# A change to a kernel

A Trainium2 kernel in raw Bass. Each change is traced through the code before it is run; then its result is given, and at the end why.

## The reference

~~~python
import numpy as np
import jax
import jax.numpy as jnp
def _softmax(x, axis=-1):
    return jax.nn.softmax(x, axis=axis)
def _gelu(x):
    return jax.nn.gelu(x, approximate=True)
def _silu(x):
    return jax.nn.silu(x)
def _sigmoid(x):
    return jax.nn.sigmoid(x)
def _layernorm(x, axis=-1, eps=1e-05):
    m = jnp.mean(x, axis=axis, keepdims=True)
    v = jnp.var(x, axis=axis, keepdims=True)
    return (x - m) / jnp.sqrt(v + eps)
def _scatter_add(tgt, idx, src, axis=0):
    return tgt.at[idx].add(src)
def _segment_sum(src, seg, n):
    return jax.ops.segment_sum(src, seg, n)
kernel_name = 'mk_rec_standalone_d1_rec_r8_242de6'
def setup_inputs(seed: int=0):
    np.random.seed(seed)
    _w = jnp.asarray
    def _rec_inputs():
        import jax
        import jax.numpy as jnp
        _rk = jax.random.key(seed)
        r_x = -0.000718957 + 1.00057 * jax.random.normal(jax.random.fold_in(_rk, 1), (512, 40, 32), jnp.float32)
        return r_x
    r_x = _rec_inputs()
    def _L0_rec_setup():
        import jax, jax.numpy as jnp
        import numpy as np
        B, F0, D = (256, 40, 32)
        LAYER0, LAYER1 = (128, 128)
        key = jax.random.key(seed)
        k1, k2, k3 = jax.random.split(key, 3)
        x = jax.random.normal(k1, (B, F0, D), dtype=jnp.float32)
        W0 = jax.random.normal(k2, (F0, F0, LAYER0), dtype=jnp.float32) * 0.05
        b0 = jnp.zeros((LAYER0,), dtype=jnp.float32)
        W1 = jax.random.normal(k3, (F0, LAYER0 // 2, LAYER1), dtype=jnp.float32) * 0.05
        b1 = jnp.zeros((LAYER1,), dtype=jnp.float32)
        return {'x': x, 'W0': W0, 'b0': b0, 'W1': W1, 'b1': b1}
    _L0_rec_all = _L0_rec_setup()
    _L0_rec_in = {k: v for k, v in _L0_rec_all.items() if k in ('W0', 'b0', 'W1', 'b1')}
    del _L0_rec_all
    return {'r_x': r_x, 'L0_rec_W0': _L0_rec_in['W0'], 'L0_rec_b0': _L0_rec_in['b0'], 'L0_rec_W1': _L0_rec_in['W1'], 'L0_rec_b1': _L0_rec_in['b1']}
def reference(r_x, L0_rec_W0, L0_rec_b0, L0_rec_W1, L0_rec_b1):
    import jax
    import jax.numpy as jnp
    def _L0_rec_ref(x, W0, b0, W1, b1):
        import jax, jax.numpy as jnp
        import numpy as np
        B, F0, D = (256, 40, 32)
        LAYER0, LAYER1 = (128, 128)
        h0 = jax.nn.relu(jnp.einsum('bid,bjd,ijs->bsd', x, x, W0) + b0[None, :, None])
        half = LAYER0 // 2
        next_hidden, direct0 = (h0[:, :half, :], h0[:, half:, :])
        direct1 = jax.nn.relu(jnp.einsum('bid,bjd,ijs->bsd', x, next_hidden, W1) + b1[None, :, None])
        result = jnp.concatenate([direct0, direct1], axis=1)
        return jnp.sum(result, axis=-1)
    y = _L0_rec_ref(r_x, L0_rec_W0, L0_rec_b0, L0_rec_W1, L0_rec_b1)
    return y
_drawn_inputs = setup_inputs
def setup_inputs(seed=0):
    import zlib
    import numpy as np
    out = dict(_drawn_inputs(seed))
    spreads = {'L0_rec_b0': (0.0, 0.312), 'L0_rec_b1': (0.0, 0.1)}
    factors = {}
    for name, (base, spread) in spreads.items():
        noise = np.random.default_rng([zlib.crc32(name.encode()), seed]).standard_normal(out[name].shape)
        drawn = base * np.exp(spread * noise) if base else spread * noise
        out[name] = jnp.asarray(drawn.astype(out[name].dtype))
    for name, factor in factors.items():
        out[name] = (out[name] * factor).astype(out[name].dtype)
    return out
~~~

## The kernel

This version passes the check below.

~~~python
from contextlib import ExitStack
import numpy as np
import concourse.bass as bass
from concourse import mybir
B, F, D = 512, 40, 32
S0, S1 = 128, 128
HALF = S0 // 2
N = B * D
NC = 512
CHUNKS = N // NC
BC = NC // D
ROT = 128 // F
K0 = ROT * F
T0 = (F // 2 + 1) // ROT
K1 = 128
T1 = F * HALF // K1
GROUPS = 4
FG = F // GROUPS
TG = T1 // GROUPS
FR = 16
FSTEP = 8
POOL, DVE, NATIVE = "pool", "dve", "native"
LAG = 3
SLOTS = 7
RING = 3
def _a(i, mode):
    return [(0, 0, tuple(t for t in (2 * i, 2 * i + 1) if t < T0), mode)]
def _s(u, mode_a, mode_b):
    return [(1, 0, (u, TG + u), mode_a), (1, 2, (2 * TG + u, 3 * TG + u), mode_b)]
STEPS0 = [_a(i, DVE) for i in range(4)]
STEPS1 = [_s(u, POOL, POOL) for u in range(TG)]
FIRST = [_a(i, NATIVE) for i in range(4)]
FULL = [STEPS0[0], STEPS1[0], STEPS0[1], STEPS1[1], STEPS0[2],
        STEPS1[2], STEPS0[3], STEPS1[3], STEPS1[4]]
LAST = STEPS1
PHASES = {"first": FIRST, "full": FULL, "last": LAST}
WAYS = (POOL, DVE, NATIVE)
LAYER0_END = 1 + max(k for k, p in enumerate(x for step in FULL for x in step) if p[0] == 0)
def pairs(phase):
    return [p for step in PHASES[phase] for p in step]
def counted(phase, k, ways):
    return sum(p[3] in ways for p in pairs(phase)[:k])
def done(c, phase, k, ways=WAYS):
    if phase == "first":
        return counted(phase, k, ways)
    return counted("full", 99, ways) * c + (counted("first", 99, ways) + counted(phase, k, ways))
def step_start(phase, s):
    return sum(len(x) for x in PHASES[phase][:s])
def slot(u, phase, k):
    return k % SLOTS if phase == "first" else (4 + 14 * (1 + u) + k) % SLOTS
def sel_tables():
    rot = np.zeros((128, T0, 128), np.float32)
    rep = np.zeros((128, TG, 128), np.float32)
    for q in range(T0):
        for p in range(K0):
            f = (p // ROT + ROT * q + p % ROT) % F
            g = f // FG
            for half in range(2):
                rot[32 * g + 2 * (f - FSTEP * g) + half, q, p] = 1
    for g in range(GROUPS):
        for u in range(TG):
            for p in range(K1):
                f = 2 * (TG * g + u) + p // HALF
                for half in range(2):
                    rep[32 * g + 2 * (f - FSTEP * g) + half, u, p] = 1
    p = np.arange(128)
    flags = np.stack([p % 2 == 1, p % ROT > 0, p % ROT < ROT - 1], 1).astype(np.float32)
    return np.concatenate([rot, rep], 1), flags
def build(nc, xT, w0_ij, w0_ji, w1, b0, b1, sel_dram, flags_dram, yT):
    f32, f32r = mybir.dt.float32, mybir.dt.float32r
    ALU, ACT = mybir.AluOpType, mybir.ActivationFunctionType
    T = T0 + T1
    NSEL = T0 + TG
    with ExitStack() as ctx:
        def sb(name, shape, dt=f32):
            return ctx.enter_context(nc.sbuf_tensor(name, shape, dt))
        def sem(name):
            return ctx.enter_context(nc.semaphore(name))
        w_in = sb("w_in", [128, T, S0])
        w0_back = sb("w0_back", [128, T0, S0])
        w = sb("w", [128, T0, S0])
        w_hi = sb("w_hi", [128, T, S0], f32r)
        w_lo = sb("w_lo", [128, T, S0], f32r)
        sel_in = sb("sel_in", [128, NSEL, 128])
        sel = sb("sel", [128, NSEL, 128], f32r)
        flags = sb("flags", [128, 3])
        bias0 = sb("bias0", [128, 1])
        bias0h = sb("bias0h", [128, 1])
        bias1 = sb("bias1", [128, 1])
        x_rows = sb("x_rows", [128, RING, NC])
        x_cut = sb("x_cut", [128, NC], f32r)
        x_half = sb("x_half", [128, RING, NC], f32r)
        x_left = sb("x_left", [128, RING, NC])
        h = sb("h", [128, RING, NC])
        direct0 = sb("direct0", [128, RING, NC])
        direct1 = sb("direct1", [128, RING, NC])
        prod = sb("prod", [128, SLOTS, 2, NC])
        prod_hi = sb("prod_hi", [128, SLOTS, 2, NC], f32r)
        prod_lo = sb("prod_lo", [128, SLOTS, 2, NC], f32r)
        y0 = sb("y0", [128, B])
        y1 = sb("y1", [128, B])
        bc1 = ctx.enter_context(nc.psum_tensor("bc1", [128, GROUPS, NC], f32))
        bc0 = ctx.enter_context(nc.psum_tensor("bc0", [128, 2, NC], f32))
        acc0 = ctx.enter_context(nc.psum_tensor("acc0", [128, NC], f32))
        acc1 = ctx.enter_context(nc.psum_tensor("acc1", [128, NC], f32))
        sel_loaded = sem("sel_loaded")
        w0_loaded, w1_loaded, bias_loaded = sem("w0_loaded"), sem("w1_loaded"), sem("bias_loaded")
        x_rows_loaded = [sem(f"x_rows_loaded{i}") for i in range(RING)]
        x_left_loaded = [sem(f"x_left_loaded{i}") for i in range(RING)]
        sel_ready = sem("sel_ready")
        w0_summed, w0_hi_ready, w0_ready = sem("w0_summed"), sem("w0_hi_ready"), sem("w0_ready")
        w1_hi_ready, w1_ready = sem("w1_hi_ready"), sem("w1_ready")
        x_cut_ready = sem("x_cut_ready")
        x_half_ready = sem("x_half_ready")
        bc_ready = sem("bc_ready")
        prod_ready = sem("prod_ready")
        hi_ready = sem("hi_ready")
        lo_ready = sem("lo_ready")
        dve_lo_ready = sem("dve_lo_ready")
        pair_done = sem("pair_done")
        h_ready = sem("h_ready")
        direct0_ready = sem("direct0_ready")
        direct1_ready = sem("direct1_ready")
        y_ready = sem("y_ready")
        y_stored = sem("y_stored")
        block = ctx.enter_context(nc.Block())
        def weight(t):
            return w[:K0, t, :] if t < T0 else w_in[:, t, :]
        def chunks(engine, chunk):
            chunk(-1, -2, 0, "first")
            chunk(0, -1, 0, "full")
            loops = (CHUNKS - 2) // RING - 1
            with engine.Fori(0, loops) as it:
                for u in range(RING):
                    chunk(it * RING + (1 + u), u, it, "full")
            for c in range(1 + RING * loops, CHUNKS - 1):
                chunk(c, (c - 1) % RING, (c - 1) // RING, "full")
            chunk(CHUNKS - 1, (CHUNKS - 2) % RING, (CHUNKS - 2) // RING, "last")
        def ring(u, ahead=0):
            return (1 + u + ahead) % RING
        def filling(u, it, ahead):
            return it + ((1 + u + ahead) // RING + 1)
        @block.sync
        def _(sp):
            def load_chunk(c, i):
                x_of = xT[:, bass.ds(c * NC, NC)].unsqueeze(1)
                for g in range(GROUPS):
                    sp.dma_start(x_rows[32 * g:32 * g + 32, i, :],
                                 x_of[FSTEP * g:FSTEP * g + FR].broadcast_to([FR, 2, NC])).then_inc(x_rows_loaded[i], 16)
                sp.dma_start(x_left[:K0, i, :], x_of.broadcast_to([F, ROT, NC])).then_inc(x_left_loaded[i], 16)
            sp.dma_start(sel_in[:], sel_dram).then_inc(sel_loaded, 16)
            load_chunk(0, 0)
            load_chunk(1, 1)
            load_chunk(2, 2)
            def refill(c, i):
                sp.wait_ge(x_half_ready, c - (RING - 1))
                sp.wait_ge(prod_ready, done(c - (RING + 1), "full", 14))
                load_chunk(c, i)
            loops = (CHUNKS - RING - 1) // RING
            refill(RING, 0)
            with sp.Fori(0, loops) as it:
                for u in range(RING):
                    refill(it * RING + (RING + 1 + u), (1 + u) % RING)
            for c in range(RING + 1 + RING * loops, CHUNKS):
                refill(c, c % RING)
            sp.wait_ge(y_ready, 1)
            sp.dma_start(yT[:HALF, :], y0[HALF:, :]).then_inc(y_stored, 16)
            sp.dma_start(yT[HALF:, :], y1[:]).then_inc(y_stored, 16)
            sp.wait_ge(y_stored, 32)
        @block.gpsimd
        def _(pool):
            def halve(c, i):
                pool.wait_ge(x_cut_ready, c + 1)
                nc.gpsimd.tensor_tensor(x_half[:, i, :], x_rows[:, i, :], x_cut[:].bitcast(f32),
                                        ALU.subtract).then_inc(x_half_ready, 1)
            halve(0, 0)
            halve(1, 1)
            def chunk(c, u, it, phase):
                for k, (layer, bank, tiles, mode) in enumerate(pairs(phase)):
                    if mode == POOL:
                        s, rows, nt = slot(u, phase, k), K0 if layer == 0 else K1, len(tiles)
                        pool.wait_ge(hi_ready, done(c, phase, k + 1, (POOL, DVE)))
                        nc.gpsimd.tensor_tensor(prod_lo[:rows, s, :nt, :], prod[:rows, s, :nt, :],
                                                prod_hi[:rows, s, :nt, :].bitcast(f32),
                                                ALU.subtract).then_inc(lo_ready, 1)
                    if phase == "full" and k == X_AT and not (isinstance(c, int) and c + 2 >= CHUNKS):
                        pool.wait_ge(bc_ready, done(c, phase, k))
                        halve(c + 2, ring(u, 2))
            chunks(pool, chunk)
        @block.scalar
        def _(act):
            act.dma_start(w_in[:K0, :T0, :], w0_ij).then_inc(w0_loaded, 16)
            act.dma_start(w0_back[:K0], w0_ji).then_inc(w0_loaded, 16)
            act.dma_start(flags[:], flags_dram).then_inc(bias_loaded, 16)
            act.dma_start(bias0[:], b0).then_inc(bias_loaded, 16)
            act.dma_start(bias0h[:HALF], b0[:HALF]).then_inc(bias_loaded, 16)
            act.dma_start(bias0h[HALF:], b0[:HALF]).then_inc(bias_loaded, 16)
            act.dma_start(bias1[:], b1).then_inc(bias_loaded, 16)
            act.dma_start(w_in[:, T0:, :], w1).then_inc(w1_loaded, 16)
            def cut(c, i, times):
                act.wait_ge(x_rows_loaded[i], times * (16 * GROUPS))
                if not isinstance(c, int) or c > 0:
                    act.wait_ge(x_half_ready, c)
                nc.scalar.activation(x_cut[:], x_rows[:, i, :], ACT.Copy, scale=flags[:, 0:1]).then_inc(x_cut_ready, 1)
            act.wait_ge(bias_loaded, 80)
            cut(0, 0, 1)
            act.wait_ge(sel_loaded, 16)
            nc.scalar.copy(sel[:], sel_in[:]).then_inc(sel_ready, 1)
            act.wait_ge(w0_summed, 1)
            nc.scalar.copy(w_hi[:K0, :T0, :], w[:K0, :, :]).then_inc(w0_hi_ready, 1)
            cut(1, 1, 1)
            def read_acc0(c, u):
                if isinstance(c, int) and c == 0:
                    act.wait_ge(pair_done, done(-1, "first", len(pairs("first"))))
                else:
                    act.wait_ge(pair_done, done(c - 1, "full", LAYER0_END))
                i = ring(u)
                nc.scalar.activation(h[:HALF, i, :], acc0[:HALF, :], ACT.Relu, bias=bias0h[:HALF])
                nc.scalar.activation(h[HALF:, i, :], acc0[:HALF, :], ACT.Relu, bias=bias0h[HALF:]).then_inc(h_ready, 1)
                nc.scalar.activation(direct0[HALF:, i, :], acc0[HALF:, :], ACT.Relu, bias=bias0[HALF:]).then_inc(direct0_ready, 1)
            def read_acc1(c, u, phase="full", k=14):
                act.wait_ge(pair_done, done(c, phase, k))
                nc.scalar.activation(direct1[:, ring(u), :], acc1[:], ACT.Relu, bias=bias1[:]).then_inc(direct1_ready, 1)
            def chunk(c, u, it, phase):
                for k, (layer, bank, tiles, mode) in enumerate(pairs(phase)):
                    if phase != "first" and k == (1 if phase == "full" else 0):
                        read_acc0(c, u)
                    if mode != NATIVE:
                        s, rows, nt = slot(u, phase, k), K0 if layer == 0 else K1, len(tiles)
                        act.wait_ge(prod_ready, done(c, phase, k + 1))
                        of = bc0[:rows, :nt, :] if mode == DVE else prod[:rows, s, :nt, :]
                        nc.scalar.copy(prod_hi[:rows, s, :nt, :], of).then_inc(hi_ready, 1)
                    if phase != "first" and k == ACC1_AT and not (isinstance(c, int) and c == 0):
                        read_acc1(c - 1, u - 1)
                    if phase == "full" and k == X_AT and not (isinstance(c, int) and c + 2 >= CHUNKS):
                        cut(c + 2, ring(u, 2), filling(u, it, 2))
                if phase == "first":
                    act.wait_ge(w1_loaded, 16)
                    nc.scalar.copy(w_hi[:, T0:, :], w_in[:, T0:, :]).then_inc(w1_hi_ready, 1)
                if phase == "last":
                    read_acc1(c, u, "last", 10)
            chunks(act, chunk)
        @block.vector
        def _(dve):
            dve.wait_ge(w0_loaded, 32)
            dve.wait_ge(bias_loaded, 80)
            for t, flag in ((0, 1), (T0 - 1, 2)):
                nc.vector.scalar_tensor_tensor(w[:K0, t, :], w0_back[:K0, t, :], flags[:K0, flag:flag + 1],
                                               w_in[:K0, t, :], ALU.mult, ALU.add)
            nc.vector.tensor_tensor(w[:K0, 1:T0 - 1, :], w_in[:K0, 1:T0 - 1, :], w0_back[:K0, 1:T0 - 1, :],
                                    ALU.add).then_inc(w0_summed, 1)
            dve.wait_ge(w0_hi_ready, 1)
            nc.vector.tensor_tensor(w_lo[:K0, :T0, :], w[:K0, :, :], w_hi[:K0, :T0, :].bitcast(f32),
                                    ALU.subtract).then_inc(w0_ready, 1)
            def reduce0(c, i):
                dve.wait_ge(direct0_ready, c + 1)
                nc.vector.tensor_reduce(y0[HALF:, bass.ds(c * BC, BC)],
                                        direct0[HALF:, i, :].rearrange("p (b d) -> p b d", d=D),
                                        mybir.AxisListType.X, ALU.add)
            def reduce1(c, i):
                dve.wait_ge(direct1_ready, c + 1)
                return nc.vector.tensor_reduce(y1[:, bass.ds(c * BC, BC)],
                                               direct1[:, i, :].rearrange("p (b d) -> p b d", d=D),
                                               mybir.AxisListType.X, ALU.add)
            def low(c, u, phase, k):
                layer, bank, tiles, mode = pairs(phase)[k]
                s, rows, nt = slot(u, phase, k), K0 if layer == 0 else K1, len(tiles)
                dve.wait_ge(hi_ready, done(c, phase, k + 1, (POOL, DVE)))
                nc.vector.tensor_tensor(prod_lo[:rows, s, :nt, :], bc0[:rows, :nt, :],
                                        prod_hi[:rows, s, :nt, :].bitcast(f32), ALU.subtract).then_inc(dve_lo_ready, 1)
            def chunk(c, u, it, phase):
                owed = None
                for k, (layer, bank, tiles, mode) in enumerate(pairs(phase)):
                    s, rows, nt = slot(u, phase, k), K0 if layer == 0 else K1, len(tiles)
                    dve.wait_ge(bc_ready, done(c, phase, k + 1))
                    if layer == 0:
                        if tiles[0] == 0:
                            i = ring(u, 1)
                            dve.wait_ge(x_left_loaded[i], filling(u, it, 1) * 16)
                        i = ring(u, 1)
                        fixed, moving = x_left, bc0
                    else:
                        if tiles[0] == 0:
                            dve.wait_ge(h_ready, c + 1)
                        i = ring(u)
                        fixed, moving = h, bc1
                    if phase != "first" and not (isinstance(c, int) and c == 0 and 4 + k < SLOTS):
                        dve.wait_ge(pair_done, done(c, phase, k) - (SLOTS - 1))
                    other = fixed[:rows, i, :].unsqueeze(1).broadcast_to([rows, nt, NC])
                    to = bc0[:rows, :nt, :] if mode == DVE else prod[:rows, s, :nt, :]
                    nc.vector.tensor_tensor(to, moving[:rows, bank:bank + nt, :], other,
                                            ALU.mult).then_inc(prod_ready, 1)
                    if owed is not None and k == owed + LOW_LAG:
                        low(c, u, phase, owed)
                        owed = None
                    if mode == DVE:
                        owed = k
                    if phase == "full" and k == 0:
                        low(c, u, phase, owed)
                        owed = None
                    if phase != "first" and k == REDUCE_AT:
                        reduce0(c, ring(u))
                        if not (isinstance(c, int) and c == 0):
                            reduce1(c - 1, ring(u, -1))
                if owed is not None:
                    low(c, u, phase, owed)
                if phase == "first":
                    dve.wait_ge(w1_hi_ready, 1)
                    nc.vector.tensor_tensor(w_lo[:, T0:, :], w_in[:, T0:, :], w_hi[:, T0:, :].bitcast(f32),
                                            ALU.subtract).then_inc(w1_ready, 1)
                if phase == "last":
                    reduce1(c, ring(u)).then_inc(y_ready, 1)
            chunks(dve, chunk)
        @block.tensor
        def _(pe):
            def broadcast(c, u, phase, st):
                k = step_start(phase, st)
                layer = PHASES[phase][st][0][0]
                tiles = PHASES[phase][st][0][2]
                if layer == 0:
                    if tiles[0] == 0:
                        pe.wait_ge(x_half_ready, c + 2)
                    i = ring(u, 1)
                    if phase == "first":
                        if k:
                            pe.wait_ge(prod_ready, k)
                    elif isinstance(c, int) and c == 0 and tiles[0] == 0:
                        pe.wait_ge(prod_ready, done(-1, "first", 4))
                    else:
                        pe.wait_ge(dve_lo_ready, done(c, phase, k, (DVE,)))
                    for e, t in enumerate(tiles):
                        last = nc.tensor.matmul(bc0[:K0, e, :], sel[:, t, :K0], x_half[:, i, :], start=True, stop=True)
                    last.then_inc(bc_ready, 1)
                else:
                    i = ring(u)
                    if not (isinstance(c, int) and c == 0 and tiles[0] == 0):
                        pe.wait_ge(prod_ready, prev_of_layer(c, phase, st, 1))
                    for g in range(GROUPS):
                        r = slice(32 * g, 32 * g + 32)
                        last = nc.tensor.matmul(bc1[:, g, :], sel[r, T0 + tiles[0], :], x_half[r, i, :],
                                                start=True, stop=True)
                        if g % 2:
                            last.then_inc(bc_ready, 1)
            def prev_of_layer(c, phase, st, layer):
                for p in range(st - 1, -1, -1):
                    if PHASES[phase][p][0][0] == layer:
                        return done(c, phase, step_start(phase, p) + len(PHASES[phase][p]))
                if isinstance(c, int) and c == 0:
                    return done(-1, "first", 4)
                for p in range(8, -1, -1):
                    if FULL[p][0][0] == layer:
                        return done(c - 1, "full", step_start("full", p) + len(FULL[p]))
            def contract(c, u, phase, st):
                k0 = step_start(phase, st)
                for k, (layer, bank, tiles, mode) in enumerate(PHASES[phase][st], k0):
                    s, rows = slot(u, phase, k), K0 if layer == 0 else K1
                    acc = acc1 if layer else acc0
                    first, final = tiles[0] == 0, tiles[-1] == (T0 if layer == 0 else T1) - 1
                    if first and layer == 0 and phase == "first":
                        pe.wait_ge(w0_ready, 1)
                    if first and layer == 1 and isinstance(c, int) and c == 0:
                        pe.wait_ge(w1_ready, 1)
                    if first and layer == 0 and phase != "first":
                        pe.wait_ge(direct0_ready, c + 1)
                    if first and layer == 1 and not (isinstance(c, int) and c == 0):
                        pe.wait_ge(direct1_ready, c)
                    at = 0 if layer == 0 else T0
                    if mode == NATIVE:
                        pe.wait_ge(prod_ready, done(c, phase, k + 1))
                        for e, t in enumerate(tiles):
                            last = nc.tensor.matmul(acc[:], weight(at + t), prod[:rows, s, e, :],
                                                    start=(first and e == 0), stop=(final and e == len(tiles) - 1))
                    else:
                        pe.wait_ge(hi_ready, done(c, phase, k + 1, (POOL, DVE)))
                        for e, t in enumerate(tiles):
                            nc.tensor.matmul(acc[:], w_hi[:rows, at + t, :], prod_hi[:rows, s, e, :],
                                             start=(first and e == 0), stop=False)
                            nc.tensor.matmul(acc[:], w_lo[:rows, at + t, :], prod_hi[:rows, s, e, :],
                                             start=False, stop=False)
                        if mode == POOL:
                            pe.wait_ge(lo_ready, done(c, phase, k + 1, (POOL,)))
                        else:
                            pe.wait_ge(dve_lo_ready, done(c, phase, k + 1, (DVE,)))
                        for e, t in enumerate(tiles):
                            last = nc.tensor.matmul(acc[:], w_hi[:rows, at + t, :], prod_lo[:rows, s, e, :],
                                                    start=False, stop=(final and e == len(tiles) - 1))
                    last.then_inc(pair_done, 1)
            pe.wait_ge(sel_ready, 1)
            for st in range(LAG):
                broadcast(-1, -2, "first", st)
            def chunk(c, u, it, phase):
                steps = PHASES[phase]
                for st in range(len(steps)):
                    ahead = st + LAG
                    if ahead < len(steps):
                        broadcast(c, u, phase, ahead)
                    elif phase != "last":
                        last_next = isinstance(c, int) and c + 1 == CHUNKS - 1
                        broadcast(c + 1, u + 1, "last" if last_next else "full", ahead - len(steps))
                    contract(c, u, phase, st)
            chunks(pe, chunk)
X_AT = 8
ACC1_AT = 3
REDUCE_AT = 6
LOW_LAG = 2
def kernel(r_x, L0_rec_W0, L0_rec_b0, L0_rec_W1, L0_rec_b1):
    import concourse.bacc as bacc
    from concourse.bass_utils import run_bass_kernel_spmd
    f32 = mybir.dt.float32
    x = np.asarray(r_x)
    w0 = np.asarray(L0_rec_W0)
    w1 = np.asarray(L0_rec_W1)
    p, q = np.ogrid[:K0, :T0]
    i = p // ROT + 0 * q
    j = (i + ROT * q + p % ROT) % F
    sel, flags = sel_tables()
    arrays = {
        "x_dram": np.ascontiguousarray(x.transpose(1, 0, 2).reshape(F, N)),
        "w0_ij_dram": np.ascontiguousarray(w0[i, j]),
        "w0_ji_dram": np.ascontiguousarray(w0[j, i]),
        "w1_dram": np.ascontiguousarray(w1.reshape(T1, K1, S1).transpose(1, 0, 2)),
        "b0_dram": np.asarray(L0_rec_b0).reshape(S0, 1),
        "b1_dram": np.asarray(L0_rec_b1).reshape(S1, 1),
        "sel_dram": sel,
        "flags_dram": flags,
    }
    nc = bacc.Bacc("TRN2", target_bir_lowering=False, num_devices=1)
    d = {k: nc.dram_tensor(k, v.shape, f32, kind="ExternalInput").ap() for k, v in arrays.items()}
    y = nc.dram_tensor("y_dram", (S0 - HALF + S1, B), f32, kind="ExternalOutput").ap()
    build(nc, d["x_dram"], d["w0_ij_dram"], d["w0_ji_dram"], d["w1_dram"], d["b0_dram"],
          d["b1_dram"], d["sel_dram"], d["flags_dram"], y)
    r = run_bass_kernel_spmd(nc, [arrays], core_ids=[0])
    return np.ascontiguousarray(r.results[0]["y_dram"].T)
~~~

## The check

Each version is built for the chip and then run in the instruction-level simulator with its race detector on. The run must end, and the outputs must be finite and agree with the reference within bounds. A version can fail by a data race, a semaphore race, a deadlock, NaN or inf, wrong values, a read of memory that it has not written, or a refusal by the build. The simulator fills memory that was never written with NaN and refuses most reads of bytes that still belong to an earlier tile.

## Change 1, to the kernel above

~~~diff
--- before.py
+++ after.py
@@ -20,8 +20,9 @@
 FR = 16
 FSTEP = 8
 POOL, DVE, NATIVE = "pool", "dve", "native"
-LAG = 3
-SLOTS = 7
+LAG = 4
+PROD_SLOTS = 5
+SLOTS = {0: 2, 1: 6}
 RING = 3
 def _a(i, mode):
     return [(0, 0, tuple(t for t in (2 * i, 2 * i + 1) if t < T0), mode)]
@@ -46,8 +47,21 @@
     return counted("full", 99, ways) * c + (counted("first", 99, ways) + counted(phase, k, ways))
 def step_start(phase, s):
     return sum(len(x) for x in PHASES[phase][:s])
-def slot(u, phase, k):
-    return k % SLOTS if phase == "first" else (4 + 14 * (1 + u) + k) % SLOTS
+def of_layer(phase, layer):
+    return [k for k, p in enumerate(pairs(phase)) if p[0] == layer]
+def slot(u, phase, k, slots):
+    layer = pairs(phase)[k][0]
+    at = of_layer(phase, layer)
+    return ((1 + u) % RING * len(of_layer("full", layer)) + at.index(k)) % slots
+def earlier(c, phase, k, n):
+    layer = pairs(phase)[k][0]
+    here, full = of_layer(phase, layer), of_layer("full", layer)
+    at = here.index(k) - n
+    if at >= 0:
+        return done(c, phase, here[at] + 1)
+    if isinstance(c, int) and c <= 0:
+        return None
+    return done(c - 1, "full", full[at] + 1)
 def sel_tables():
     rot = np.zeros((128, T0, 128), np.float32)
     rep = np.zeros((128, TG, 128), np.float32)
@@ -94,9 +108,9 @@
         h = sb("h", [128, RING, NC])
         direct0 = sb("direct0", [128, RING, NC])
         direct1 = sb("direct1", [128, RING, NC])
-        prod = sb("prod", [128, SLOTS, 2, NC])
-        prod_hi = sb("prod_hi", [128, SLOTS, 2, NC], f32r)
-        prod_lo = sb("prod_lo", [128, SLOTS, 2, NC], f32r)
+        prod = sb("prod", [128, PROD_SLOTS, 2, NC])
+        prod_hi = [sb(f"prod_hi{i}", [128, SLOTS[i], 2, NC], f32r) for i in (0, 1)]
+        prod_lo = [sb(f"prod_lo{i}", [128, SLOTS[i], 2, NC], f32r) for i in (0, 1)]
         y0 = sb("y0", [128, B])
         y1 = sb("y1", [128, B])
         bc1 = ctx.enter_context(nc.psum_tensor("bc1", [128, GROUPS, NC], f32))
@@ -178,10 +192,11 @@
             def chunk(c, u, it, phase):
                 for k, (layer, bank, tiles, mode) in enumerate(pairs(phase)):
                     if mode == POOL:
-                        s, rows, nt = slot(u, phase, k), K0 if layer == 0 else K1, len(tiles)
+                        s, rows, nt = slot(u, phase, k, SLOTS[layer]), K0 if layer == 0 else K1, len(tiles)
                         pool.wait_ge(hi_ready, done(c, phase, k + 1, (POOL, DVE)))
-                        nc.gpsimd.tensor_tensor(prod_lo[:rows, s, :nt, :], prod[:rows, s, :nt, :],
-                                                prod_hi[:rows, s, :nt, :].bitcast(f32),
+                        p = slot(u, phase, k, PROD_SLOTS)
+                        nc.gpsimd.tensor_tensor(prod_lo[layer][:rows, s, :nt, :], prod[:rows, p, :nt, :],
+                                                prod_hi[layer][:rows, s, :nt, :].bitcast(f32),
                                                 ALU.subtract).then_inc(lo_ready, 1)
                     if phase == "full" and k == X_AT and not (isinstance(c, int) and c + 2 >= CHUNKS):
                         pool.wait_ge(bc_ready, done(c, phase, k))
@@ -226,10 +241,13 @@
                     if phase != "first" and k == (1 if phase == "full" else 0):
                         read_acc0(c, u)
                     if mode != NATIVE:
-                        s, rows, nt = slot(u, phase, k), K0 if layer == 0 else K1, len(tiles)
+                        s, rows, nt = slot(u, phase, k, SLOTS[layer]), K0 if layer == 0 else K1, len(tiles)
                         act.wait_ge(prod_ready, done(c, phase, k + 1))
-                        of = bc0[:rows, :nt, :] if mode == DVE else prod[:rows, s, :nt, :]
-                        nc.scalar.copy(prod_hi[:rows, s, :nt, :], of).then_inc(hi_ready, 1)
+                        last = earlier(c, phase, k, SLOTS[layer])
+                        if last is not None:
+                            act.wait_ge(pair_done, last)
+                        of = bc0[:rows, :nt, :] if mode == DVE else prod[:rows, slot(u, phase, k, PROD_SLOTS), :nt, :]
+                        nc.scalar.copy(prod_hi[layer][:rows, s, :nt, :], of).then_inc(hi_ready, 1)
                     if phase != "first" and k == ACC1_AT and not (isinstance(c, int) and c == 0):
                         read_acc1(c - 1, u - 1)
                     if phase == "full" and k == X_AT and not (isinstance(c, int) and c + 2 >= CHUNKS):
@@ -264,14 +282,14 @@
                                                mybir.AxisListType.X, ALU.add)
             def low(c, u, phase, k):
                 layer, bank, tiles, mode = pairs(phase)[k]
-                s, rows, nt = slot(u, phase, k), K0 if layer == 0 else K1, len(tiles)
+                s, rows, nt = slot(u, phase, k, SLOTS[layer]), K0 if layer == 0 else K1, len(tiles)
                 dve.wait_ge(hi_ready, done(c, phase, k + 1, (POOL, DVE)))
-                nc.vector.tensor_tensor(prod_lo[:rows, s, :nt, :], bc0[:rows, :nt, :],
-                                        prod_hi[:rows, s, :nt, :].bitcast(f32), ALU.subtract).then_inc(dve_lo_ready, 1)
+                nc.vector.tensor_tensor(prod_lo[layer][:rows, s, :nt, :], bc0[:rows, :nt, :],
+                                        prod_hi[layer][:rows, s, :nt, :].bitcast(f32), ALU.subtract).then_inc(dve_lo_ready, 1)
             def chunk(c, u, it, phase):
                 owed = None
                 for k, (layer, bank, tiles, mode) in enumerate(pairs(phase)):
-                    s, rows, nt = slot(u, phase, k), K0 if layer == 0 else K1, len(tiles)
+                    s, rows, nt = slot(u, phase, k, SLOTS[layer]), K0 if layer == 0 else K1, len(tiles)
                     dve.wait_ge(bc_ready, done(c, phase, k + 1))
                     if layer == 0:
                         if tiles[0] == 0:
@@ -284,10 +302,13 @@
                             dve.wait_ge(h_ready, c + 1)
                         i = ring(u)
                         fixed, moving = h, bc1
-                    if phase != "first" and not (isinstance(c, int) and c == 0 and 4 + k < SLOTS):
-                        dve.wait_ge(pair_done, done(c, phase, k) - (SLOTS - 1))
+                    p = slot(u, phase, k, PROD_SLOTS)
+                    if layer == 1:
+                        at = of_layer(phase, 1).index(k)
+                        if not (isinstance(c, int) and c == 0 and at < PROD_SLOTS):
+                            dve.wait_ge(lo_ready, done(c, phase, k + 1, (POOL,)) - PROD_SLOTS)
                     other = fixed[:rows, i, :].unsqueeze(1).broadcast_to([rows, nt, NC])
-                    to = bc0[:rows, :nt, :] if mode == DVE else prod[:rows, s, :nt, :]
+                    to = bc0[:rows, :nt, :] if mode == DVE else prod[:rows, p, :nt, :]
                     nc.vector.tensor_tensor(to, moving[:rows, bank:bank + nt, :], other,
                                             ALU.mult).then_inc(prod_ready, 1)
                     if owed is not None and k == owed + LOW_LAG:
@@ -353,7 +374,8 @@
             def contract(c, u, phase, st):
                 k0 = step_start(phase, st)
                 for k, (layer, bank, tiles, mode) in enumerate(PHASES[phase][st], k0):
-                    s, rows = slot(u, phase, k), K0 if layer == 0 else K1
+                    s, rows = slot(u, phase, k, SLOTS[layer]), K0 if layer == 0 else K1
+                    p = slot(u, phase, k, PROD_SLOTS)
                     acc = acc1 if layer else acc0
                     first, final = tiles[0] == 0, tiles[-1] == (T0 if layer == 0 else T1) - 1
                     if first and layer == 0 and phase == "first":
@@ -368,21 +390,21 @@
                     if mode == NATIVE:
                         pe.wait_ge(prod_ready, done(c, phase, k + 1))
                         for e, t in enumerate(tiles):
-                            last = nc.tensor.matmul(acc[:], weight(at + t), prod[:rows, s, e, :],
+                            last = nc.tensor.matmul(acc[:], weight(at + t), prod[:rows, p, e, :],
                                                     start=(first and e == 0), stop=(final and e == len(tiles) - 1))
                     else:
                         pe.wait_ge(hi_ready, done(c, phase, k + 1, (POOL, DVE)))
                         for e, t in enumerate(tiles):
-                            nc.tensor.matmul(acc[:], w_hi[:rows, at + t, :], prod_hi[:rows, s, e, :],
+                            nc.tensor.matmul(acc[:], w_hi[:rows, at + t, :], prod_hi[layer][:rows, s, e, :],
                                              start=(first and e == 0), stop=False)
-                            nc.tensor.matmul(acc[:], w_lo[:rows, at + t, :], prod_hi[:rows, s, e, :],
+                            nc.tensor.matmul(acc[:], w_lo[:rows, at + t, :], prod_hi[layer][:rows, s, e, :],
                                              start=False, stop=False)
                         if mode == POOL:
                             pe.wait_ge(lo_ready, done(c, phase, k + 1, (POOL,)))
                         else:
                             pe.wait_ge(dve_lo_ready, done(c, phase, k + 1, (DVE,)))
                         for e, t in enumerate(tiles):
-                            last = nc.tensor.matmul(acc[:], w_hi[:rows, at + t, :], prod_lo[:rows, s, e, :],
+                            last = nc.tensor.matmul(acc[:], w_hi[:rows, at + t, :], prod_lo[layer][:rows, s, e, :],
                                                     start=False, stop=(final and e == len(tiles) - 1))
                     last.then_inc(pair_done, 1)
             pe.wait_ge(sel_ready, 1)
~~~

### Trace

1. Hunks in order.
- Constants: `LAG` 3 to 4; `SLOTS` becomes `{0: 2, 1: 6}`; `PROD_SLOTS = 5` is new.
- `slot` now counts within a layer; `of_layer` and `earlier` are new.
- `prod` has 5 slots; `prod_hi` and `prod_lo` become lists of two tensors (2 and 6 slots).
- Pool: new indices for `prod`, `prod_hi`, `prod_lo`.
- ACT: new indices plus `act.wait_ge(pair_done, last)` before the copy into `prod_hi`.
- DVE `low` and multiply: new indices; the wait on `pair_done` is removed and a wait on `lo_ready` for layer 1 takes its place.
- PE `contract`: new indices. The PE prologue and `chunk` are unprinted in the diff but use `LAG`.

2. Sizes. One slot is 2·512·4 = 4096 bytes per partition. Before: 3·7 = 21 slots. After: 5 + 8 + 8 = 21 slots. Growth is zero, so space is unaffected.

3. Pair indices. T0 = 7, T1 = 20, TG = 5. `FULL` has k = 0, 3, 6, 9 in layer 0 and 1, 2, 4, 5, 7, 8, 10–13 in layer 1: 4 and 10 pairs. `FIRST` has four native layer-0 pairs; `LAST` has ten of layer 1. For chunk c, `(1 + u) % RING` equals c % 3. Layer 1 starts at 0, 10, 20, then 0 again; 30 is a multiple of both 6 and 5, so the rotation is continuous. Layer 0 starts at 0, 4, 8, then 0; 12 is a multiple of 2. The numbering holds at the loop's wrap.

4. Can ACT overwrite a `prod_hi` slot still being read? Chunk 0, layer 1, at = 6 (k = 10): `earlier` gives here[0] = 1, so `pair_done` >= 4 + 2 = 6, which is the pair that held slot 0. Middle trip, c = 5, at = 0: full[-6] = full[4] = 7, so the wait is done(4, "full", 8) = 56 + 4 + 8 = 68; that is layer-1 pair 44, and 50 − 6 = 44. Last, c = 31, at = 9: here[3] = 3, done(31, "last", 4) = 434 + 4 + 4 = 442, which is pair 313 of layer 1, and 319 − 6 = 313. Layer 0 with n = 2 uses full[-2] and full[-1] likewise. `None` for c = 0 covers slots nobody has used, since the first phase is native. The matmul writing last increments `pair_done`, and the Trainium skill's TensorE page states that matmuls complete in program order, so it covers the earlier reads too.

5. `prod_lo`: Pool and DVE both wait for `hi_ready` of the same pair, which ACT raises only after the `pair_done` wait of step 4. The old readers are therefore finished through that chain.

6. `prod` reuse: `done(c, phase, k + 1, (POOL,)) - PROD_SLOTS` is 10c + at + 1 − 5. For pair n = 10c + at, the previous holder is n − 5, whose subtraction raises `lo_ready` to n − 4. Equal, so Pool's read is covered; ACT's read of the same slot precedes it by `hi_ready`.

7. Chunk 0 skips that wait for at < 5, yet first-phase native operands sit in `prod` slots (8 + at) % 5 = 3, 4, 0, 1. Does the DVE overwrite them under the PE? Pair k = 1 of chunk 0 waits `dve.wait_ge(h_ready, c + 1)`; `h_ready` comes from `read_acc0(0)`, which waits `pair_done` >= 4. All four native contracts precede the first overwrite. This makes the DVE's k = 1 depend on every first-phase contract, a fact to carry into the PE's issue order.

8. PE order under `LAG` = 4. Prologue: `for st in range(LAG)` issues broadcasts 0 to 3 of the first phase, with `prod_ready` waits up to 3. The DVE meets these from its first-phase multiplies, which have no wait on the PE's contracts. It passes.

9. First-phase trips of `chunk(-1, -2, 0, "first")`, len(steps) = 4, so every `ahead` lands in chunk 0, full.
- st = 0: `broadcast(0, -1, "full", 0)`, layer 0: `x_half_ready` >= 2 and `prod_ready` >= 4, both reachable without the PE's contracts. Then contract 0, `pair_done` 1.
- st = 1: full step 1, layer 1, tiles[0] = 0, c = 0, so no wait. Then contract 1, `pair_done` 2.
- st = 2: full step 2, layer 0: `dve_lo_ready` >= done(0, "full", 3, (DVE,)) = 1. The DVE does k = 0 (`bc_ready` 5), ACT copies it at k = 0 before `read_acc0`, and `if phase == "full" and k == 0` runs `low` at once. Reached. Then contract 2, `pair_done` 3.
- st = 3: full step 3, which is `STEPS1[1]`, tiles (1, 6), layer 1.

10. That broadcast's wait: tiles[0] = 1, so `pe.wait_ge(prod_ready, prev_of_layer(c, phase, st, 1))` applies. `prev_of_layer(0, "full", 3, 1)`: p = 2 is layer 0, p = 1 is layer 1, so it returns done(0, "full", 1 + 2) = 4 + 3 = 7. `prod_ready` stands at 4 from the first phase plus 1 from k = 0, that is 5.

11. Who raises it to 6 and 7? Only the DVE's multiplies k = 1 and k = 2 of chunk 0. Multiply k = 1 waits for `h_ready` >= 1. ACT raises `h_ready` only after `act.wait_ge(pair_done, done(-1, "first", 4))` = 4. `pair_done` is 3; the fourth increment belongs to `contract(-1, -2, "first", 3)`, which follows this broadcast in the PE's own code.

12. Can anything break the ring? `pair_done` is incremented only in `contract`, `h_ready` only in `read_acc0`, `prod_ready` only in the DVE's multiply. The PE's semaphore wait sits before the contract in its stream, so the contract is not reached. Under `LAG` = 3 this trip would have issued full step 2, layer 0, whose wait needs only `dve_lo_ready` 1; the layer-1 step 3 came after contract 3. The raised `LAG` closes the cycle on every schedule.

13. Remaining places: every `slot` call gained its fourth argument, `prod_hi[layer]` is indexed as a list throughout, and operands keep their engines and memories. Nothing before the stall writes shared bytes unordered: steps 4 to 7 hold for the pairs that do run.

14. Weighing: the slot scheme is consistent, but PE, DVE and ACT wait in a cycle (`prod_ready` 7, `h_ready` 1, `pair_done` 4) at the end of the first phase, independent of timing. No race or build refusal is found ahead of it. The forecast is a deadlock.

Verdict before the run: it deadlocks (chance of passing: 3 in 100).

### Result

The version deadlocked.

~~~text
DeadlockException: Deadlock detected!
simulate(): machine quiescent with 44 timeline(s) still parked — deadlock:
  core 0 I-1021: parked on SemWait { wait: SyncWait { sync_type: semaphore, id: 124, ant_name: Some("h_ready"), wait_mode: sem_ge_imm, wait_value: Some(1), wait_reg: None }, receive_overhead_ns: 7 }
  core 0 I-1669: parked on SemWait { wait: SyncWait { sync_type: semaphore, id: 119, ant_name: Some("prod_ready"), wait_mode: sem_ge_imm, wait_value: Some(7), wait_reg: None }, receive_overhead_ns: 29 }
[cut]
~~~

## Trying a fix

Steps 10 to 12 found it: I-1669 is PE's `prod_ready` 7, I-1021 DVE's `h_ready` 1; the rest is cut. `LAG = 4` repeats it at chunk 30, st 6: `broadcast` of "last" step 1 precedes the contract `h_ready` 32 needs. Both trips must contract first; other trips keep `LAG` 4.

~~~diff
--- before.py
+++ after.py
@@ -415,10 +415,14 @@
                 for st in range(len(steps)):
                     ahead = st + LAG
+                    last_next = isinstance(c, int) and c + 1 == CHUNKS - 1
+                    contract_first = (phase == "first" and st == 3) or (last_next and st == 6)
+                    if contract_first:
+                        contract(c, u, phase, st)
                     if ahead < len(steps):
                         broadcast(c, u, phase, ahead)
                     elif phase != "last":
-                        last_next = isinstance(c, int) and c + 1 == CHUNKS - 1
                         broadcast(c + 1, u + 1, "last" if last_next else "full", ahead - len(steps))
-                    contract(c, u, phase, st)
+                    if not contract_first:
+                        contract(c, u, phase, st)
             chunks(pe, chunk)
 X_AT = 8
~~~

On both trips the contract that finishes layer 0 now precedes the broadcast, so `pair_done` releases `read_acc0`, then `h_ready` and the multiplies. Neither contract needs the broadcast it overtakes. Counts per semaphore and the 21 slots stay as they were. In middle chunks step 6 is contracted two trips before layer-1 step 3 is broadcast. The remaining risk is a race that the early stall hid, in the new `prod` or `prod_hi` reuse; steps 4 to 7 speak against it. Chance of passing: 87 in 100.

The patched version passed the check.

The run confirms that the reordered contracts, with `LAG` still 4, end with correct values; it was not run on a chip. The patch cures the fault and gives up the fourth step of lead on two trips only. No run tested the chunk 30 condition alone; that need rests on the code. Which engine each message line belongs to was inferred from the waits, and the code bears it out.

## Why change 1 failed

The deciding rule comes from the code: an engine's wait stands before its own later increment, so a broadcast may not wait for products that need a contract placed after it in the PE's stream. A lag of 3 kept to this at both phase boundaries, because layer 0's last contract came before the broadcast of the next chunk's second layer-1 step.

The same rule applies at chunk 30, which the first stall hid. "last" has no layer-0 steps, so its second layer-1 step is only one step in, and a lag of 4 reaches it one trip earlier than a lag of 3. In the middle chunks that step is number 3, and the layer-0 contract is long issued.

A chip would hang too (not run), since the Trainium skill's page on debugging hangs lists unsatisfiable semaphore waits as a cause.

The trace in hindsight. The forecast was right. Steps 9 to 12 decided it, by running the first phase's trips with the new lag, and they hold. The trace stopped at that stall and did not run the boundary into "last", where the lag closes a second cycle by the code. The patched version keeps the slot scheme and passes, which supports the finding of no race in steps 4 to 7. No step rested on left-out lines.

To carry over. When an issue-ahead distance is raised in a software pipeline, run the trips of each phase and every phase boundary by hand, the last as well as the first: list which broadcast now precedes each contract, and follow its wait back to see whether that contract, or a later one, must come first.
